# A change to a kernel

A Trainium2 kernel in raw Bass. Each change is traced through the code before it is run; then its result is given, and at the end why.

## The inputs

From the reference program:

~~~python
kernel_name = 'mk_seq_postln_d2_jaxref_r8_e5ca85'
~~~

The reference program's inputs, by name, type and shape:

~~~text
L0_attn_x: float32 [4, 512, 256]
L0_ffn_w_up_q: int32 [1024, 256]
L0_ffn_w_up_scale: float32 [1024, 4]
L0_ffn_b_up: float32 [1024]
L0_ffn_w_up_lora_a: float32 [256, 16]
L0_ffn_w_up_lora_b: float32 [16, 1024]
L0_ffn_w_down_q: int32 [256, 1024]
L0_ffn_w_down_scale: float32 [256, 16]
L0_ffn_b_down: float32 [256]
L0_ffn_w_down_lora_a: float32 [1024, 16]
L0_ffn_w_down_lora_b: float32 [16, 256]
L1_attn_W_key: float32 [64, 256]
L1_attn_W_value: float32 [64, 256]
L1_attn_W_output: float32 [256, 64]
L1_attn_W_shift: float32 [256, 256]
L1_attn_gate: float32 [256]
L1_attn_time_decay: float32 [64]
L1_attn_time_first: float32 [64]
L1_attn_ln_gamma: float32 [256]
L1_attn_ln_beta: float32 [256]
L1_ffn_gate_w: float32 [256, 8]
L1_ffn_w1: float32 [8, 256, 128]
L1_ffn_b1: float32 [8, 128]
L1_ffn_w2: float32 [8, 128, 256]
L1_ffn_b2: float32 [8, 256]
L1_ffn_shared_w1: float32 [256, 256]
L1_ffn_shared_b1: float32 [256]
L1_ffn_shared_w2: float32 [256, 256]
L1_ffn_shared_b2: float32 [256]
~~~

## The kernel

This version passes the check below. Parts that the changes do not touch are left out, as marked.

~~~python
from contextlib import ExitStack
import concourse.bass as bass
from concourse import mybir
F32 = mybir.dt.float32
F32R = mybir.dt.float32r
I32 = mybir.dt.int32
ALU = mybir.AluOpType
ACT = mybir.ActivationFunctionType
AX = mybir.AxisListType
P = 128
EPS = 1e-5
BLOCK = 64
FILLER = -3.0e38
TAKEN = 3.0e38
LN_SUMS, LN_STATS, LN_AGGR, LN_DONE = 2, 6, 10, 14
def post_ln_kernel(nc, x, up_q, up_scale, b_up, up_a, up_b, dn_q, dn_scale, b_down, dn_a, dn_b,
                   w_key, w_value, w_output, w_shift, gate, time_decay, time_first, ln_gamma,
                   ln_beta, gate_w, w1, b1, w2, b2, sw1, sb1, sw2, sb2, out):
    B, T, D = x.shape
    H = up_q.shape[0]
    R = up_a.shape[1]
    S = w_key.shape[0]
    E = gate_w.shape[1]
    DT, TT, HT = D // P, T // P, H // P
    SHT = sw1.shape[1] // P
    NU = E + SHT
    assert (D, T, S, E, w1.shape[2], B) == (256, 512, 64, 8, P, 4)
    with ExitStack() as ctx:
        def sb(name, shape, dt=F32):
            return ctx.enter_context(nc.sbuf_tensor(name, shape, dt))
        def pair(name, shape):
            return sb(name + "_hi", shape, F32R), sb(name + "_lo", shape, F32R)
        def sem(name):
            return ctx.enter_context(nc.semaphore(name))
        def f32(ap):
            return ap.bitcast(F32)
        bank = {n: ctx.enter_context(nc.psum_tensor(n, [P, 512], F32))
                for n in ("T0", "T1", "U0", "U1", "D0", "D1", "M0", "M1")}
        Tb = [bank["T0"], bank["T1"]]
        Ub = [bank["U0"], bank["U1"]]
        Db = [bank["D0"], bank["D1"]]
        Mb = [bank["M0"], bank["M1"]]
        def tok(banks, t):
            return banks[t // 2][:, (t % 2) * D:(t % 2 + 1) * D]
        ident = sb("ident", [P, P])
        up_hl = pair("up_w", [P, DT, H])
        dn_hl = pair("dn_w", [P, HT, D])
# ... lines 48 to 52 left out
        w2_hl = pair("w2_w", [P, E, D])
        sw1_hl = pair("sw1_w", [P, DT, SHT * P])
        sw2_hl = pair("sw2_w", [P, SHT, D])
        b2_hl = pair("b2_rows", [P, D])
        bup_c = sb("bup_c", [P, HT])
        b1_c = sb("b1_c", [P, NU])
        bdown_bc = sb("bdown_bc", [P, D])
        decay = sb("decay", [P, T])
        kvc = sb("kvc", [P, 4])
        stage_moe = sb("stage_moe", [P, E * T])
        stage_q = sb("stage_q", [P, HT * D + DT * H])
        stage_lora = sb("stage_lora", [P, 3 * H])
        stage_sw = sb("stage_sw", [P, 2 * T])
        def view(buf, at, *shape):
            n = shape[0] * (shape[1] if len(shape) > 1 else 1) * (shape[2] if len(shape) > 2 else 1)
            ap = buf[:, at:at + n]
            if len(shape) == 2:
                return ap.rearrange("p (a b) -> p a b", a=shape[0])
            if len(shape) == 3:
                return ap.rearrange("p (a b c) -> p a b c", a=shape[0], b=shape[1])
            return ap
        w1r = view(stage_moe, 0, E, DT, P)
        w2r = view(stage_moe, E * D, E, D)
        GB = 4
        gbc = view(stage_moe, 0, GB, T)
# ... lines 78 to 83 left out
        x2 = view(stage_q, 0, TT, D)
        x1 = view(stage_q, TT * D, TT, D)
        x1res = view(stage_q, 2 * TT * D, TT, D)
        rbuf = view(stage_q, 3 * TT * D, 2, T)
        upb = view(stage_lora, 0, H)
        dna = view(stage_lora, H, HT, P)
        dnaT = view(stage_lora, 2 * H, H)
        tanh_k = view(stage_lora, 0, T)
        ex_k = view(stage_lora, T, T)
        wkv = view(stage_lora, 2 * T, T)
        states = view(stage_lora, 3 * T, T)
        gbuf = view(stage_lora, 2 * H, 2, T)
        sw1r = view(stage_sw, 0, DT, SHT * P)
        sw2r = view(stage_sw, T, SHT, D)
        gAT = view(stage_sw, 0, T)
# ... lines 99 to 102 left out
        upa = obuf[:, 0, :].rearrange("p (t r) -> p t r", t=DT)
        dnb, upaT, gamma_bc = obuf[:, 1, :], obuf[:, 2, :], obuf[:, 3, :]
# ... lines 105 to 107 left out
        kvr = gB[:, 0:2, :].rearrange("p t c -> p (t c)")
        wor = gB[:, 2:4, :]
        gwr = sb("gwr", [P, DT, E])
        b2r = sb("b2r", [P, D])
        gate_bc = sb("gate_bc", [P, D])
        keep_bc = gate_bc
        gate_c = sb("gate_c", [P, 2 * DT])
        beta_bc = sb("beta_bc", [P, D])
        kvb = sb("kvb", [P, D])
        tdec = sb("tdec", [P, 2])
        mhalf = sb("mhalf", [P, TT])
        pad = sb("pad", [P, 1])
# ... lines 120 to 127 left out
        esum = sb("esum", [P, DT])
        erec = sb("erec", [P, DT])
        prob = sb("prob", [P, DT, D])
        PT_hl = pair("PT", [P, DT, D])
        x1T_hl = pair("x1T", [P, DT, T])
        st_hl = PT_hl[0][:].rearrange("p t d -> p (t d)")
        x3 = [x3_0, x1]
# ... lines 135 to 141 left out
        gates = sb("gates", [P, TT, E])
        gates_hi = sb("gates_hi", [P, TT, E], F32R)
        gAT_r = sb("gAT_r", [P, T], F32R)
        r_hi = [sb(f"r_hi{i}", [P, T], F32R) for i in range(2)]
        r_lo = [sb(f"r_lo{i}", [P, T], F32R) for i in range(2)]
        ysum = sb("ysum", [P, TT, D])
        stats = sb("stats", [P, TT, 6])
        mv = {n: sb(f"mv{n}", [P, TT, 2]) for n in range(1, 6)}
# ... lines 150 to 158 left out
        zeroed = sem("zeroed")
        id_ready = sem("id_ready")
        const_ready = sem("const_ready")
        fold_v = sem("fold_v")
# ... lines 163 to 175 left out
        t_ps = {n: sem(f"ps_{n}") for n in ("xT", "x1T", "x2T", "zT", "x3T")}
# ... lines 177 to 191 left out
        hid_r = sem("hid_r")
        hid_hi = sem("hid_hi")
        hid_lo = sem("hid_lo")
# ... lines 195 to 209 left out
        mhid_r = sem("mhid_r")
        mhid_g = sem("mhid_g")
        mhid_hi = sem("mhid_hi")
        mhid_lo = sem("mhid_lo")
        moe_ps = sem("moe_ps")
        LN_OF = {1: (attn_ps, Mb), 2: (ffn_ps, Db), 3: (shift_ps, Mb), 4: (out_ps, Mb),
                 5: (moe_ps, Db)}
        N_GATE, N_SOFT, N_KV = 21, 5, 3
        L0 = [("x_split",), ("xT",), ("energy",), ("softmax",), ("PT",), ("attn",),
              ("ln_stats", 1), ("ln_apply", 1), ("x1T",)]
        L1 = [("x2T",), ("shift",), ("ln_stats", 3), ("ln_apply", 3), ("zT",), ("kv",), ("wkv",),
              ("outp",), ("ln_stats", 4), ("ln_apply", 4), ("x3T",), ("logits",), ("gating",),
              ("gT",)]
        FFN = [("up", 0), ("up", 1)]
        for k in range(HT):
            FFN += [("down", k)] + ([("up", k + 2)] if k + 2 < HT else [])
        FFN += [("ln_stats", 2), ("ln_apply", 2)]
        MOE = [("eup", 0), ("eup", 1), ("gbias",)]
        for k in range(NU):
            MOE += [("edown", k)] + ([("eup", k + 2)] if k + 2 < NU else [])
        MOE += [("ln_stats", 5), ("ln_apply", 5)]
        def of(b, steps):
            return [(s[0], b, *s[1:]) for s in steps]
        def woven(main, side, at):
            res = []
            for i, s in enumerate(main):
                res.append(s)
                res += [side[n] for n, a in enumerate(at) if a == i]
            return res
        AT_L1 = [1, 2, 4, 5, 6, 7, 8, 9, 10, 11, 13, 14, 15, 17]
        AT_L0 = [2, 3, 4, 5, 7, 10, 12, 13, 20]
        AT_L0_FFN = [1, 2, 3, 4, 6, 8, 10, 11, 15]
        AT_L1_MOE = [3, 4, 6, 7, 8, 10, 11, 12, 14, 15, 18, 19, 20, 22]
        PROLOGUE = (of(0, [("x_split",), ("xT",), ("energy",)]) + [("fold_up", 0)]
                    + of(0, [("softmax",), ("PT",), ("attn",), ("ln_stats", 1)])
                    + [("fold_down", 0)] + of(0, [("ln_apply", 1), ("x1T",)]) + [("fold_l1", 0)]
                    + woven(of(0, FFN), of(1, L0), AT_L0_FFN) + [("fold_moe", 0)])
        def middle(i):
            return (woven(of(i + 1, FFN), of(i, L1), AT_L1)
                    + woven(of(i, MOE), of(i + 2, L0), AT_L0))
        LAST = (woven(of(B - 1, FFN), of(B - 2, L1), AT_L1)
                + woven(of(B - 2, MOE), of(B - 1, L1), AT_L1_MOE) + of(B - 1, MOE))
        def slot(b):
            return 1 if isinstance(b, int) and b == B - 1 else 0
        def run(eng, ops):
            for s in PROLOGUE:
                if s[0] in ops:
                    ops[s[0]](*s[1:])
            for i in range(B - 2):
                for s in middle(i):
                    if s[0] in ops:
                        ops[s[0]](*s[1:])
            for s in LAST:
                if s[0] in ops:
                    ops[s[0]](*s[1:])
        block = ctx.enter_context(nc.Block())
        @block.sync
        def _(sp):
            def load_x(b):
                sp.dma_start(xin[:], x[b].rearrange("(t p) d -> p t d", p=P)).then_inc(ld_x, 16)
            load_x(0)
            sp.dma_start(upq, up_q.rearrange("(k p) d -> p k d", p=P)).then_inc(ld_up, 16)
            sp.dma_start(ups[:], up_scale.rearrange("(k p) c -> p k c", p=P)).then_inc(ld_up, 16)
            sp.wait_ge(zeroed, 1)
            sp.dma_start(upa[:, :, 0:R], up_a.rearrange("(t p) r -> p t r", p=P)).then_inc(ld_up, 16)
            sp.dma_start(upb[0:R, :], up_b).then_inc(ld_up, 16)
            sp.dma_start(bup_c[:], b_up.rearrange("(k p) -> p k", p=P),
                         allow_slow_non_contiguous=True).then_inc(ld_up, 16)
            sp.dma_start(dnq, dn_q.rearrange("(t p) h -> p t h", p=P)).then_inc(ld_dn, 16)
            sp.dma_start(dns[:], dn_scale.rearrange("(t p) c -> p t c", p=P)).then_inc(ld_dn, 16)
            sp.dma_start(dna[:, :, 0:R], dn_a.rearrange("(k p) r -> p k r", p=P)).then_inc(ld_dn, 16)
            sp.dma_start(dnb[0:R, :], dn_b).then_inc(ld_dn, 16)
            sp.dma_start(w1r, w1.rearrange("e (t p) h -> p e t h", p=P)).then_inc(ld_moe, 16)
            sp.dma_start(w2r, w2.rearrange("e p d -> p e d")).then_inc(ld_moe, 16)
            sp.dma_start(sw1r, sw1.rearrange("(t p) h -> p t h", p=P)).then_inc(ld_moe, 16)
            sp.dma_start(sw2r, sw2.rearrange("(t p) d -> p t d", p=P)).then_inc(ld_moe, 16)
            sp.dma_start(b2r[1:1 + E, :], b2).then_inc(ld_moe, 16)
            sp.dma_start(b2r[1 + E:1 + 2 * E, :], b2).then_inc(ld_moe, 16)
            sp.dma_start(b2r[1 + 2 * E:2 + 2 * E, :], sb2.rearrange("(a d) -> a d", a=1)).then_inc(ld_moe, 16)
            sp.dma_start(b1_c[:, 0:E], b1.rearrange("e p -> p e"),
                         allow_slow_non_contiguous=True).then_inc(ld_moe, 16)
            sp.dma_start(b1_c[:, E:NU], sb1.rearrange("(k p) -> p k", p=P),
                         allow_slow_non_contiguous=True).then_inc(ld_moe, 16)
            sp.dma_start(gwr[:], gate_w.rearrange("(t p) e -> p t e", p=P)).then_inc(ld_moe, 16)
            sp.wait_ge(ln[1], LN_SUMS)
            load_x(1)
            def save(b):
                sp.wait_ge(ln[5], b * LN_DONE + LN_DONE)
                sp.dma_start(out[b].rearrange("(t p) d -> p t d", p=P), obuf[:]).then_inc(saved, 16)
            for i in range(B - 2):
                sp.wait_ge(ln[1], (i + 1) * LN_DONE + LN_SUMS)
                sp.dma_start(xin[:], x.rearrange("b (t p) d -> b p t d", p=P)[bass.ds(i + 2, 1)].rearrange("a p t d -> (a p) t d")).then_inc(ld_x, 16)
                sp.wait_ge(ln[5], i * LN_DONE + LN_DONE)
                sp.dma_start(out.rearrange("b (t p) d -> b p t d", p=P)[bass.ds(i, 1)].rearrange("a p t d -> (a p) t d"), obuf[:]).then_inc(saved, 16)
            for b in (B - 2, B - 1):
                save(b)
            sp.wait_ge(saved, 16 * (B + 1))
        @block.gpsimd
        def _(pool):
            g = nc.gpsimd
            g.memset(upa, 0.0)
            g.memset(upb, 0.0)
            g.memset(dna, 0.0)
            g.memset(dnb, 0.0)
            g.memset(b2r[:], 0.0).then_inc(zeroed, 1)
            g.memset(ident[:], 0.0).then_inc(id_ready, 1)
            pool.wait_ge(id_ready, 1)
            g.affine_select(out=ident[:], in_=ident[:], compare_op=ALU.not_equal, fill=1.0, base=0,
                            pattern=[[-1, P]], channel_multiplier=1).then_inc(id_ready, 1)
            g.memset(mhalf[:], -0.5).then_inc(const_ready, 1)
            g.memset(logit[:], FILLER).then_inc(const_ready, 1)
            def x_split(b):
                pool.wait_ge(ld_x, b * 16 + 16)
                if not (isinstance(b, int) and b < 2):
                    pool.wait_ge(shift_ps, (b - 2) * 2 + 2)
                g.tensor_copy(x_hl[0][:], xin[:]).then_inc(x_parts, 1)
                pool.wait_ge(x_parts, b * 2 + 1)
                g.tensor_tensor(x_hl[1][:], xin[:], f32(x_hl[0][:]), ALU.subtract).then_inc(x_parts, 1)
            def ln_stats(b, n):
                if n == 1:
                    pool.wait_ge(const_ready, 3)
                pool.wait_ge(ln[n], b * LN_DONE + LN_AGGR)
                g.tensor_scalar(veps[:], mv[n][:, :, 1], EPS, None, ALU.add).then_inc(ln_eps[n], 1)
                pool.wait_ge(ln_eps[n], b + 1)
                g.tensor_tensor(rstd[n][:], veps[:], mhalf[:], ALU.pow).then_inc(ln_r[n], 1)
            def bias_row(b):
                pool.wait_ge(ld_bc, 16 * 5)
                if isinstance(b, int) and b == 0:
                    pool.wait_ge(dn_lo, 4)
                else:
                    pool.wait_ge(ln[2], (b - 1) * LN_DONE + LN_SUMS)
                pool.wait_ge(ln[1], b * LN_DONE + LN_DONE)
                for t in range(TT):
                    op = g.tensor_tensor(x1res[:, t, :], x1[:, t, :], bdown_bc[:], ALU.add)
                    op.then_inc(res1, 1)
            def keep_row(b):
                pool.wait_ge(fold_a, 3)
                pool.wait_ge(fold_v, 8)
                pool.wait_ge(ln[2], b * LN_DONE + LN_DONE)
                for t in range(TT):
                    g.tensor_tensor(x2keep[:, t, :], x2[:, t, :], keep_bc[:], ALU.mult).then_inc(keep2, 1)
            def fold_moe(_):
                pool.wait_ge(ld_moe, 16 * 10)
                parts = [(gw_hl, gwr), (b2_hl, b2r), (w1_hl, w1r), (w2_hl, w2r), (sw1_hl, sw1r),
                         (sw2_hl, sw2r)]
                for n, (hl, raw) in enumerate(parts):
                    g.tensor_copy(hl[0][:], raw[:]).then_inc(wsplit, 1)
                    pool.wait_ge(wsplit, 2 * n + 1)
                    g.tensor_tensor(hl[1][:], raw[:], f32(hl[0][:]), ALU.subtract).then_inc(wsplit, 1)
            def fold_l1(_):
                pool.wait_ge(l1_ps, 2)
                g.memset(gA[:], 0.0).then_inc(const_ready, 1)
                pool.wait_ge(const_ready, 4)
                g.memset(gA[:, :, 1 + 2 * E:2 + 2 * E], 1.0).then_inc(const_ready, 1)
                g.memset(gB[:], 0.0).then_inc(const_ready, 1)
            def gT(b):
                pool.wait_ge(gT_sb, b * 3 + 1)
                for e in range(GB):
                    g.drain()
                    g.partition_broadcast(gbc[:, e, :], gAT[32 * e:32 * e + 1, :],
                                          channels=P).then_inc(g_bc, 1)
                g.drain()
            def eup(b, k):
                if k + GB < E:
                    pool.wait_ge(gT_sb, b * 3 + 2)
                    pool.wait_ge(mhid_g, b * E + k + 1)
                    g.drain()
                    g.partition_broadcast(gbc[:, k, :], gBT[32 * k:32 * k + 1, :],
                                          channels=P).then_inc(g_bc, 1)
                    g.drain()
            def ln_apply(b, n):
                if n == 1:
                    bias_row(b)
                if n == 2:
                    keep_row(b)
            run(pool, {"x_split": x_split, "ln_stats": ln_stats, "ln_apply": ln_apply, "gT": gT,
                       "eup": eup, "fold_down": fold_moe, "fold_l1": fold_l1})
        @block.scalar
        def _(act):
            a = nc.scalar
            for dst, src in ((bdown_bc, b_down), (gate_bc, gate), (gamma_bc, ln_gamma),
                             (beta_bc, ln_beta)):
                act.dma_start(dst[:], src.rearrange("(a d) -> a d", a=1).to_broadcast((P, D))).then_inc(ld_bc, 16)
            act.dma_start(gate_c[:, 0:DT], gate.rearrange("(t p) -> p t", p=P),
                          allow_slow_non_contiguous=True).then_inc(ld_bc, 16)
            act.dma_start(shr[:], w_shift.rearrange("(t p) d -> p t d", p=P)).then_inc(ld_l1, 16)
            act.dma_start(kvr[0:S, :], w_value).then_inc(ld_l1, 16)
            act.dma_start(kvr[S:2 * S, :], w_key).then_inc(ld_l1, 16)
            act.dma_start(wor[:, :, 0:S], w_output.rearrange("(t p) s -> p t s", p=P)).then_inc(ld_l1, 16)
            act.dma_start(wor[:, :, S:2 * S], w_output.rearrange("(t p) s -> p t s", p=P)).then_inc(ld_l1, 16)
            act.dma_start(tdec[0:S, 0:1], time_decay.rearrange("(s a) -> s a", a=1)).then_inc(ld_l1, 16)
            act.dma_start(tdec[S:2 * S, 0:1], time_first.rearrange("(s a) -> s a", a=1)).then_inc(ld_l1, 16)
            def turned(name, hl, b):
                for t in range(DT):
                    act.wait_ge(t_ps[name], b * DT + t + 1)
                    a.activation(hl[0][:, t, :], Tb[t][:], ACT.Copy).then_inc(t_hi[name], 1)
            def softmax(b):
                act.wait_ge(soft_v, b * N_SOFT + 2)
                for i in range(DT):
                    a.activation(prob[:, i, :], Mb[0][:, i * D:(i + 1) * D], ACT.Exp, bias=nmx[:, i:i + 1],
                                 accum_out=esum[:, i:i + 1]).then_inc(soft_e, 1)
            def PT(b):
                act.wait_ge(PT_ps, b + 1)
                a.activation(PT_hl[0][:].rearrange("p t d -> p (t d)"), Mb[1][:], ACT.Copy).then_inc(PT_hi, 1)
            def fold_up(_):
                act.wait_ge(lora_t, 1)
                a.activation(upaT[:], Db[1][:, 0:D], ACT.Copy).then_inc(lora_sb, 1)
                for i in range(2):
                    act.wait_ge(lora_t, 2 + i)
                    a.activation(dnaT[:, i * 512:(i + 1) * 512], Ub[i][:], ACT.Copy).then_inc(lora_sb, 1)
                for n in range(4):
                    act.wait_ge(up_ps, n + 1)
                    a.activation(up_hl[0][:, n // 2, (n % 2) * 512:(n % 2 + 1) * 512], (Db + Ub)[n][:],
                                 ACT.Copy).then_inc(up_hi, 1)
            def fold_down(_):
                for n in range(4):
                    act.wait_ge(dn_ps, n + 1)
                    a.activation(dn_hl[0][:, 2 * n:2 * n + 2, :].rearrange("p k d -> p (k d)"),
                                 (Db + Ub)[n][:], ACT.Copy).then_inc(dn_hi, 1)
                act.wait_ge(ld_bc, 16 * 5)
                a.activation(gate_bc[:], gate_bc[:], ACT.Tanh, scale=0.5).then_inc(fold_a, 1)
                a.activation(gate_c[:, DT:2 * DT], gate_c[:, 0:DT], ACT.Tanh, scale=0.5).then_inc(fold_a, 1)
                act.wait_ge(ld_l1, 16 * 7)
                a.activation(tdec[:, 1:2], tdec[:, 0:1], ACT.Exp).then_inc(fold_a, 1)
            def fold_l1(_):
                act.wait_ge(l1_ps, 1)
                a.activation(sh_hl[0][:].rearrange("p t d -> p (t d)"), Mb[0][:], ACT.Copy).then_inc(l1_hi, 1)
                act.wait_ge(l1_ps, 2)
                a.activation(kv_hl[0][:].rearrange("p t d -> p (t d)"), Mb[1][:, 0:D], ACT.Copy).then_inc(l1_hi, 1)
                a.activation(wo_hl[0][:], Mb[1][:, D:2 * D], ACT.Copy).then_inc(l1_hi, 1)
            def up(b, k):
                act.wait_ge(hid_ps, b * HT + k + 1)
                a.activation(rbuf[:, k % 2, :], Ub[k % 2][:], ACT.Relu, bias=bup_c[:, k:k + 1]).then_inc(hid_r, 1)
                act.wait_ge(hid_r, b * HT + k + 1)
                a.activation(r_hi[k % 2][:], rbuf[:, k % 2, :], ACT.Copy).then_inc(hid_hi, 1)
            def kv(b):
                act.wait_ge(kv_ps, b + 1)
                a.activation(tanh_k[S:2 * S, :], Mb[0][S:2 * S, :], ACT.Tanh, bias=kvc[S:2 * S, 1:2],
                             scale=0.5).then_inc(kv_act, 1)
                act.wait_ge(kv_act, b * 2 + 1)
                a.activation(ex_k[0:S, :], tanh_k[S:2 * S, :], ACT.Exp, bias=kvc[S:2 * S, 2:3],
                             scale=kvc[S:2 * S, 2:3]).then_inc(kv_act, 1)
            def states_hi(b):
                act.wait_ge(kv_v, b * N_KV + 2)
                a.activation(st_hl[0:S, :], states[0:S, :], ACT.Copy).then_inc(st_hi, 1)
            def gating(b):
                act.wait_ge(gate_v, b * N_GATE + 11)
                a.activation(gexp[:], gexp[:], ACT.Exp).then_inc(gate_e, 1)
            def gT(b):
                act.wait_ge(gT_ps, b * 2 + 1)
                a.activation(gAT, Tb[0][:], ACT.Copy).then_inc(gT_sb, 1)
                act.wait_ge(gT_ps, b * 2 + 2)
                a.activation(gBT, Tb[1][:], ACT.Copy).then_inc(gT_sb, 1)
                a.activation(gAT_r[:], Tb[0][:], ACT.Copy).then_inc(gT_sb, 1)
            def eup(b, k):
                act.wait_ge(mhid_ps, b * NU + k + 1)
                a.activation(rbuf[:, k % 2, :], Ub[k % 2][:], ACT.Gelu, bias=b1_c[:, k:k + 1]).then_inc(mhid_r, 1)
                if k < E:
                    act.wait_ge(mhid_g, b * E + k + 1)
                    src = gbuf
                else:
                    act.wait_ge(mhid_r, b * NU + k + 1)
                    src = rbuf
                a.activation(r_hi[k % 2][:], src[:, k % 2, :], ACT.Copy).then_inc(mhid_hi, 1)
            run(act, {
                "xT": lambda b: turned("xT", xT_hl, b), "x1T": lambda b: turned("x1T", x1T_hl, b),
                "x2T": lambda b: turned("x2T", x2T_hl, b), "zT": lambda b: turned("zT", zT_hl, b),
# ... lines 477 to 480 left out
        def _(dve):
            v = nc.vector
            v.memset(pad[:], 0.0).then_inc(saved, 16)
            v.memset(decay[:], 1.0).then_inc(const_ready, 1)
            def turned(name, hl, b):
                for t in range(DT):
                    dve.wait_ge(t_hi[name], b * DT + t + 1)
                    v.tensor_tensor(hl[1][:, t, :], Tb[t][:], f32(hl[0][:, t, :]), ALU.subtract).then_inc(t_lo[name], 1)
            def ln_stats(b, n):
                ready, banks = LN_OF[n]
                res = {1: xin, 2: x1res, 3: x2keep, 4: x2, 5: x3[slot(b)]}[n]
# ... lines 492 to 507 left out
            def ln_apply(b, n):
                dst = {1: x1, 2: x2, 3: z, 4: x3[slot(b)], 5: obuf}[n]
                if n == 5:
                    dve.wait_ge(saved, b * 16 + 16)
                dve.wait_ge(ln_r[n], b + 1)
                for t in range(TT):
                    v.tensor_scalar(dst[:, t, :], ysum[:, t, :], mv[n][:, t, 0:1], rstd[n][:, t:t + 1],
                                    ALU.subtract, ALU.mult).then_inc(ln[n], 1)
            def softmax(b):
                base = b * N_SOFT
                dve.wait_ge(energy_ps, b + 1)
                v.tensor_reduce(mx[:], Mb[0][:].rearrange("p (i j) -> p i j", i=DT), AX.X, ALU.max).then_inc(soft_v, 1)
                dve.wait_ge(soft_v, base + 1)
                v.tensor_scalar(nmx[:], mx[:], -1.0, None, ALU.mult).then_inc(soft_v, 1)
                dve.wait_ge(soft_e, b * DT + DT)
                v.reciprocal(erec[:], esum[:]).then_inc(soft_v, 1)
                dve.wait_ge(soft_v, base + 3)
                for i in range(DT):
                    v.tensor_scalar(prob[:, i, :], prob[:, i, :], erec[:, i:i + 1], None, ALU.mult).then_inc(soft_v, 1)
            def PT(b):
                dve.wait_ge(PT_hi, b + 1)
                v.tensor_tensor(PT_hl[1][:].rearrange("p t d -> p (t d)"), Mb[1][:],
                                f32(PT_hl[0][:]).rearrange("p t d -> p (t d)"), ALU.subtract).then_inc(PT_lo, 1)
            def dequant(dst, q, scale, n):
                v.scalar_tensor_tensor(
                    out=dst.rearrange("p k (c j) -> p (k c) j", j=BLOCK),
                    in0=q.rearrange("p k (c j) -> p (k c) j", j=BLOCK), scalar=-7.5,
                    in1=scale[:].rearrange("p k (c a) -> p (k c) a", a=1).to_broadcast((P, n, BLOCK)),
                    op0=ALU.add, op1=ALU.mult).then_inc(fold_v, 1)
            def fold_up(_):
                dve.wait_ge(ld_up, 16 * 5)
                dequant(wq, upq, ups, HT * D // BLOCK)
                for n in range(4):
                    dst = (slice(None), n // 2, slice((n % 2) * 512, (n % 2 + 1) * 512))
                    dve.wait_ge(up_hi, n + 1)
                    v.tensor_tensor(up_hl[1][dst], (Db + Ub)[n][:], f32(up_hl[0][dst]), ALU.subtract).then_inc(up_lo, 1)
            def fold_down(_):
                dve.wait_ge(ld_dn, 16 * 4)
                dequant(wqd, dnq, dns, DT * H // BLOCK)
                for n in range(4):
                    dve.wait_ge(dn_hi, n + 1)
                    v.tensor_tensor(dn_hl[1][:, 2 * n:2 * n + 2, :].rearrange("p k d -> p (k d)"), (Db + Ub)[n][:],
                                    f32(dn_hl[0][:, 2 * n:2 * n + 2, :]).rearrange("p k d -> p (k d)"),
                                    ALU.subtract).then_inc(dn_lo, 1)
                dve.wait_ge(fold_a, 2)
                v.tensor_scalar(gate_c[:, 0:DT], gate_c[:, DT:2 * DT], 0.5, 0.5, ALU.mult, ALU.add).then_inc(fold_v, 1)
                v.tensor_scalar(keep_bc[:], gate_bc[:], -0.5, 0.5, ALU.mult, ALU.add).then_inc(fold_v, 1)
                dve.wait_ge(ld_l1, 16 * 7)
                dve.wait_ge(fold_v, 4)
                for t in range(DT):
                    v.tensor_scalar(shr[:, t, :], shr[:, t, :], gate_c[:, t:t + 1], None, ALU.mult).then_inc(fold_v, 1)
                v.tensor_tensor(kvb[:], kvr[:], beta_bc[:], ALU.mult).then_inc(fold_v, 1)
                v.tensor_tensor(kvr[:], kvr[:], gamma_bc[:], ALU.mult).then_inc(fold_v, 1)
                dve.wait_ge(fold_v, 8)
                v.tensor_reduce(kvc[:, 0:1], kvb[:], AX.X, ALU.add).then_inc(fold_v, 1)
                dve.wait_ge(fold_v, 9)
                v.tensor_scalar(kvc[:, 1:2], kvc[:, 0:1], 0.5, None, ALU.mult).then_inc(fold_v, 1)
                dve.wait_ge(fold_a, 3)
                v.tensor_scalar(kvc[:, 2:3], tdec[:, 1:2], -0.5, None, ALU.mult).then_inc(fold_v, 1)
                dve.wait_ge(const_ready, 3)
                v.tensor_scalar(decay[0:S, :], decay[0:S, :], tdec[0:S, 1:2], None, ALU.mult).then_inc(fold_v, 1)
            def fold_l1(_):
                dve.wait_ge(l1_hi, 1)
                v.tensor_tensor(sh_hl[1][:].rearrange("p t d -> p (t d)"), Mb[0][:],
                                f32(sh_hl[0][:]).rearrange("p t d -> p (t d)"), ALU.subtract).then_inc(l1_lo, 1)
                dve.wait_ge(l1_hi, 3)
                v.tensor_tensor(kv_hl[1][:].rearrange("p t d -> p (t d)"), Mb[1][:, 0:D],
                                f32(kv_hl[0][:]).rearrange("p t d -> p (t d)"), ALU.subtract).then_inc(l1_lo, 1)
                v.tensor_tensor(wo_hl[1][:], Mb[1][:, D:2 * D], f32(wo_hl[0][:]), ALU.subtract).then_inc(l1_lo, 1)
            def up(b, k):
                dve.wait_ge(hid_hi, b * HT + k + 1)
                v.tensor_tensor(r_lo[k % 2][:], rbuf[:, k % 2, :], f32(r_hi[k % 2][:]), ALU.subtract).then_inc(hid_lo, 1)
            def recur(b):
                dve.wait_ge(kv_act, b * 2 + 2)
                if isinstance(b, int) and b == 0 or True:
                    dve.wait_ge(fold_v, 12)
                v.scalar_tensor_tensor(out=wkv[0:S, :], in0=Mb[0][0:S, :], scalar=kvc[0:S, 0:1],
                                       in1=ex_k[0:S, :], op0=ALU.add, op1=ALU.mult).then_inc(kv_v, 1)
                dve.wait_ge(kv_v, b * N_KV + 1)
                v.tensor_tensor_scan(states[0:S, :], decay[0:S, :], wkv[0:S, :], 0.0, ALU.mult, ALU.add).then_inc(kv_v, 1)
                dve.wait_ge(st_hi, b + 1)
                v.tensor_tensor(st_hl[S:2 * S, :], states[0:S, :], f32(st_hl[0:S, :]), ALU.subtract).then_inc(kv_v, 1)
            def gating(b):
                base, n = b * N_GATE, [0]
                def step(op):
                    op.then_inc(gate_v, 1)
                    n[0] += 1
                def settle():
                    dve.wait_ge(gate_v, base + n[0])
# ... lines 597 to 626 left out
                while n[0] < N_GATE:
                    step(v.memset(pad[:], 0.0))
            def eup(b, k):
                src = rbuf
                if k < E:
                    dve.wait_ge(mhid_r, b * NU + k + 1)
                    dve.wait_ge(g_bc, b * E + k + 1)
                    v.tensor_tensor(gbuf[:, k % 2, :], rbuf[:, k % 2, :], gbc[:, k % GB, :], ALU.mult).then_inc(mhid_g, 1)
                    src = gbuf
                dve.wait_ge(mhid_hi, b * NU + k + 1)
                v.tensor_tensor(r_lo[k % 2][:], src[:, k % 2, :], f32(r_hi[k % 2][:]), ALU.subtract).then_inc(mhid_lo, 1)
            run(dve, {
                "xT": lambda b: turned("xT", xT_hl, b), "x1T": lambda b: turned("x1T", x1T_hl, b),
                "x2T": lambda b: turned("x2T", x2T_hl, b), "zT": lambda b: turned("zT", zT_hl, b),
# ... lines 641 to 644 left out
        def _(pe):
            mm = nc.tensor.matmul
            def three(dst, w_hl, m_hl, cols, rows, first, last):
                for i, (w, m) in enumerate(((0, 0), (0, 1), (1, 0))):
                    op = mm(dst, w_hl[w][cols], m_hl[m][rows], start=first and i == 0,
                            stop=last and i == 2, skip_group_check=True)
                return op
            def turn(src, name, after, b, count):
                for t in range(DT):
                    for c in range(TT):
                        if t == 0:
                            pe.wait_ge(after, b * count + count - TT + c + 1)
                        op = nc.tensor.transpose(Tb[t][:, c * P:(c + 1) * P], src[:, c, t * P:(t + 1) * P], ident[:])
                    op.then_inc(t_ps[name], 1)
            def xT(b):
                pe.wait_ge(id_ready, 2)
                pe.wait_ge(ld_x, b * 16 + 16)
                for t in range(DT):
                    for c in range(TT):
                        op = nc.tensor.transpose(Tb[t][:, c * P:(c + 1) * P], xin[:, c, t * P:(t + 1) * P], ident[:])
                    op.then_inc(t_ps["xT"], 1)
            def energy(b):
                pe.wait_ge(x_parts, b * 2 + 2)
                for i in range(DT):
                    for c in range(TT):
                        op = three(Mb[0][:, i * D:(i + 1) * D], x_hl, x_hl, (slice(None), c, slice(i * P, (i + 1) * P)),
                                   (slice(None), c, slice(None)), c == 0, c == TT - 1)
                op.then_inc(energy_ps, 1)
            def PT(b):
                pe.wait_ge(soft_v, b * N_SOFT + 5)
                for j in range(DT):
                    for i in range(DT):
                        op = nc.tensor.transpose(Mb[1][:, j * D + i * P:j * D + (i + 1) * P],
                                                 prob[:, i, j * P:(j + 1) * P], ident[:])
                op.then_inc(PT_ps, 1)
            def attn(b):
                pe.wait_ge(PT_lo, b + 1)
                pe.wait_ge(t_lo["xT"], b * DT + DT)
                for c in range(TT):
                    for j in range(DT):
                        op = three(tok(Mb, c), xT_hl, PT_hl, (slice(None), j, slice(c * P, (c + 1) * P)),
                                   (slice(None), j, slice(None)), j == 0, j == DT - 1)
                    if c % 2:
                        op.then_inc(attn_ps, 1)
# ... lines 689 to 709 left out
            def fold_down(_):
                pe.wait_ge(fold_v, 2)
                for n in range(4):
# ... lines 713 to 722 left out
                    op.then_inc(dn_ps, 1)
            def fold_l1(_):
                pe.wait_ge(ln[1], LN_SUMS)
                pe.wait_ge(fold_v, 8)
                for t in range(DT):
                    for e in range(DT):
# ... lines 729 to 735 left out
                op.then_inc(l1_ps, 1)
            def x1T(b):
                turn(x1, "x1T", ln[1], b, LN_DONE)
            def up(b, k):
                if k == 0:
                    pe.wait_ge(dn_lo, 4)
                    pe.wait_ge(t_lo["x1T"], b * DT + DT)
                for t in range(DT):
                    op = three(Ub[k % 2][:], up_hl, x1T_hl, (slice(None), t, slice(k * P, (k + 1) * P)),
                               (slice(None), t, slice(None)), t == 0, t == DT - 1)
                op.then_inc(hid_ps, 1)
            def down_of(k, hl, first, last):
                for c in range(TT):
                    op = three(tok(Db, c), (r_hi[k % 2], r_lo[k % 2]), hl, (slice(None), slice(c * P, (c + 1) * P)),
                               (slice(None), k if hl is not sw2_hl else k - E, slice(None)), first and c % 2 == 0, last)
                    if last and c % 2:
                        op.then_inc(moe_ps if hl is not dn_hl else ffn_ps, 1)
            def down(b, k):
                pe.wait_ge(hid_lo, b * HT + k + 1)
                down_of(k, dn_hl, k == 0, k == HT - 1)
            def x2T(b):
                turn(x2, "x2T", ln[2], b, LN_DONE)
            def shift(b):
                pe.wait_ge(l1_lo, 3)
                pe.wait_ge(t_lo["x2T"], b * DT + DT)
                for c in range(TT):
                    s = (c + TT // 2) % TT
                    for t in range(DT):
                        op = three(tok(Mb, c), x2T_hl, sh_hl, (slice(None), t, slice(s * P, (s + 1) * P)),
                                   (slice(None), t, slice(None)), t == 0, t == DT - 1)
                    if c % 2:
                        op.then_inc(shift_ps, 1)
            def zT(b):
                turn(z, "zT", ln[3], b, LN_DONE)
            def kv(b):
                pe.wait_ge(t_lo["zT"], b * DT + DT)
                for t in range(DT):
                    op = three(Mb[0][:], kv_hl, zT_hl, (slice(None), t, slice(None)), (slice(None), t, slice(None)),
                               t == 0, t == DT - 1)
                op.then_inc(kv_ps, 1)
            def outp(b):
                pe.wait_ge(kv_v, b * N_KV + 3)
                for c in range(TT):
                    for n in range(2):
                        op = mm(tok(Mb, c), st_hl[:, c * P:(c + 1) * P], wo_hl[n][:], start=n == 0, stop=n == 1,
                                skip_group_check=True)
                    if c % 2:
                        op.then_inc(out_ps, 1)
            def x3T(b):
                turn(x3[slot(b)], "x3T", ln[4], b, LN_DONE)
            def logits(b):
                pe.wait_ge(wsplit, 12)
                pe.wait_ge(t_lo["x3T"], b * DT + DT)
                for c in range(TT):
                    for t in range(DT):
                        op = three(Mb[1][:, c * E:(c + 1) * E], x3T_hl[slot(b)], gw_hl,
                                   (slice(None), t, slice(c * P, (c + 1) * P)), (slice(None), t, slice(None)),
                                   t == 0, t == DT - 1)
                op.then_inc(logit_ps, 1)
            def gT(b):
                pe.wait_ge(gate_v, b * N_GATE + N_GATE)
                for n, src in enumerate((gA, gB)):
                    for c in range(TT):
                        op = nc.tensor.transpose(Tb[n][:, c * P:(c + 1) * P], src[:, c, :], ident[:])
                    op.then_inc(gT_ps, 1)
            def eup(b, k):
                if k == 0:
                    pe.wait_ge(wsplit, 12)
                w, cols = (w1_hl, (slice(None), k)) if k < E else (sw1_hl, (slice(None),))
                for t in range(DT):
                    at = (*cols, t, slice(None)) if k < E else (slice(None), t, slice((k - E) * P, (k - E + 1) * P))
                    op = three(Ub[k % 2][:], w, x3T_hl[slot(b)], at, (slice(None), t, slice(None)), t == 0, t == DT - 1)
                op.then_inc(mhid_ps, 1)
            def gbias(b):
                pe.wait_ge(gT_sb, b * 3 + 3)
                pe.wait_ge(ln[2], (b + 1) * LN_DONE + LN_SUMS) if not (isinstance(b, int) and b == B - 1) else \
                    pe.wait_ge(ln[5], (b - 1) * LN_DONE + LN_SUMS)
                for c in range(TT):
                    for n in range(2):
                        mm(tok(Db, c), gAT_r[:, c * P:(c + 1) * P], b2_hl[n][:], start=n == 0 and c % 2 == 0, stop=False,
                           skip_group_check=True)
            def edown(b, k):
                pe.wait_ge(mhid_lo, b * NU + k + 1)
                down_of(k, w2_hl if k < E else sw2_hl, False, k == NU - 1)
            run(pe, {"xT": xT, "energy": energy, "PT": PT, "attn": attn, "fold_up": fold_up, "fold_down": fold_down,
                     "fold_l1": fold_l1, "x1T": x1T, "up": up, "down": down, "x2T": x2T, "shift": shift, "zT": zT,
                     "kv": kv, "outp": outp, "x3T": x3T, "logits": logits, "gT": gT, "eup": eup, "gbias": gbias,
                     "edown": edown})
_INS = ["L0_attn_x", "L0_ffn_w_up_q", "L0_ffn_w_up_scale", "L0_ffn_b_up", "L0_ffn_w_up_lora_a",
# ... lines 825 to 830 left out
def kernel(**inputs):
# ... lines 832 to 836 left out
    for name in _INS:
        a = np.ascontiguousarray(inputs[name])
        arrays[f"in_{name}"] = a
        args.append(nc.dram_tensor(f"in_{name}", a.shape, mybir.dt.from_np(a.dtype), kind="ExternalInput").ap())
    shape = inputs["L0_attn_x"].shape
    args.append(nc.dram_tensor("out_x", shape, F32, kind="ExternalOutput").ap())
# ... lines 843 to 846 left out
~~~

## The check

Each version is built for the chip and then run in the instruction-level simulator with its race detector on. The run must end, and the outputs must be finite and agree with the reference within bounds. A version can fail by a data race, a semaphore race, a deadlock, NaN or inf, wrong values, a read of memory that it has not written, or a refusal by the build. The simulator fills memory that was never written with NaN and refuses most reads of bytes that still belong to an earlier tile.

## Change 1, to the kernel above

~~~diff
--- before.py
+++ after.py
@@ -10,6 +10,7 @@
 P = 128
 EPS = 1e-5
 BLOCK = 64
+RING = 3
 FILLER = -3.0e38
 TAKEN = 3.0e38
 LN_SUMS, LN_STATS, LN_AGGR, LN_DONE = 2, 6, 10, 14
@@ -84,7 +85,7 @@
         x2 = view(stage_q, 0, TT, D)
         x1 = view(stage_q, TT * D, TT, D)
         x1res = view(stage_q, 2 * TT * D, TT, D)
-        rbuf = view(stage_q, 3 * TT * D, 2, T)
+        r_01 = view(stage_q, 3 * TT * D, 2, T)
         upb = view(stage_lora, 0, H)
         dna = view(stage_lora, H, HT, P)
         dnaT = view(stage_lora, 2 * H, H)
@@ -92,7 +93,7 @@
         ex_k = view(stage_lora, T, T)
         wkv = view(stage_lora, 2 * T, T)
         states = view(stage_lora, 3 * T, T)
-        gbuf = view(stage_lora, 2 * H, 2, T)
+        rbuf = [r_01[:, 0, :], r_01[:, 1, :], view(stage_lora, 2 * H, T)]
         sw1r = view(stage_sw, 0, DT, SHT * P)
         sw2r = view(stage_sw, T, SHT, D)
         gAT = view(stage_sw, 0, T)
@@ -113,7 +114,6 @@
         keep_bc = gate_bc
         gate_c = sb("gate_c", [P, 2 * DT])
         beta_bc = sb("beta_bc", [P, D])
-        kvb = sb("kvb", [P, D])
         tdec = sb("tdec", [P, 2])
         mhalf = sb("mhalf", [P, TT])
         pad = sb("pad", [P, 1])
@@ -128,6 +128,7 @@
         esum = sb("esum", [P, DT])
         erec = sb("erec", [P, DT])
         prob = sb("prob", [P, DT, D])
+        kvb = prob[:, 0, :]
         PT_hl = pair("PT", [P, DT, D])
         x1T_hl = pair("x1T", [P, DT, T])
         st_hl = PT_hl[0][:].rearrange("p t d -> p (t d)")
@@ -142,8 +143,8 @@
         gates = sb("gates", [P, TT, E])
         gates_hi = sb("gates_hi", [P, TT, E], F32R)
         gAT_r = sb("gAT_r", [P, T], F32R)
-        r_hi = [sb(f"r_hi{i}", [P, T], F32R) for i in range(2)]
-        r_lo = [sb(f"r_lo{i}", [P, T], F32R) for i in range(2)]
+        r_hi = [sb(f"r_hi{i}", [P, T], F32R) for i in range(RING)]
+        r_lo = [sb(f"r_lo{i}", [P, T], F32R) for i in range(RING)]
         ysum = sb("ysum", [P, TT, D])
         stats = sb("stats", [P, TT, 6])
         mv = {n: sb(f"mv{n}", [P, TT, 2]) for n in range(1, 6)}
@@ -220,14 +221,23 @@
         L1 = [("x2T",), ("shift",), ("ln_stats", 3), ("ln_apply", 3), ("zT",), ("kv",), ("wkv",),
               ("outp",), ("ln_stats", 4), ("ln_apply", 4), ("x3T",), ("logits",), ("gating",),
               ("gT",)]
-        FFN = [("up", 0), ("up", 1)]
-        for k in range(HT):
-            FFN += [("down", k)] + ([("up", k + 2)] if k + 2 < HT else [])
-        FFN += [("ln_stats", 2), ("ln_apply", 2)]
-        MOE = [("eup", 0), ("eup", 1), ("gbias",)]
-        for k in range(NU):
-            MOE += [("edown", k)] + ([("eup", k + 2)] if k + 2 < NU else [])
-        MOE += [("ln_stats", 5), ("ln_apply", 5)]
+        def units(b, up, down, n, before=(), after=()):
+            res = [(up, b, k) for k in range(LAG)] + list(before)
+            for k in range(n):
+                res += ([(up, b, k + LAG)] if k + LAG < n else []) + [(down, b, k)]
+            return res
+        LAG = 2
+        def dense(f, m):
+            res = units(f, "up", "down", HT) if f is not None else []
+            if m is not None:
+                rest = units(m, "eup", "edown", NU, before=[("gbias", m)])
+                if f is not None:
+                    res = res[:-2] + [rest[0], res[-2], rest[1], res[-1], ("ln_stats", f, 2), ("ln_apply", f, 2)]
+                    rest = rest[LAG:]
+                res += rest + [("ln_stats", m, 5), ("ln_apply", m, 5)]
+            else:
+                res += [("ln_stats", f, 2), ("ln_apply", f, 2)]
+            return res
         def of(b, steps):
             return [(s[0], b, *s[1:]) for s in steps]
         def woven(main, side, at):
@@ -236,19 +246,22 @@
                 res.append(s)
                 res += [side[n] for n, a in enumerate(at) if a == i]
             return res
-        AT_L1 = [1, 2, 4, 5, 6, 7, 8, 9, 10, 11, 13, 14, 15, 17]
-        AT_L0 = [2, 3, 4, 5, 7, 10, 12, 13, 20]
-        AT_L0_FFN = [1, 2, 3, 4, 6, 8, 10, 11, 15]
-        AT_L1_MOE = [3, 4, 6, 7, 8, 10, 11, 12, 14, 15, 18, 19, 20, 22]
-        PROLOGUE = (of(0, [("x_split",), ("xT",), ("energy",)]) + [("fold_up", 0)]
-                    + of(0, [("softmax",), ("PT",), ("attn",), ("ln_stats", 1)])
-                    + [("fold_down", 0)] + of(0, [("ln_apply", 1), ("x1T",)]) + [("fold_l1", 0)]
-                    + woven(of(0, FFN), of(1, L0), AT_L0_FFN) + [("fold_moe", 0)])
+        PLAN = {
+            "start": [("x_split", 0), ("xT", 0), ("energy", 0), ("fold_up", 0), ("softmax", 0), ("PT", 0),
+                      ("attn", 0), ("ln_stats", 0, 1), ("fold_down", 0), ("ln_apply", 0, 1), ("x1T", 0),
+                      ("fold_l1", 0)],
+            "first": [0, 1, 3, 4, 5, 7, 9, 11, 16],
+            "L1": [0, 2, 3, 4, 6, 7, 9, 10, 11, 13, 14, 15, 17, 22],
+            "L0": [20, 21, 24, 25, 27, 30, 32, 33, 39],
+            "L1_last": [19, 20, 22, 23, 24, 26, 27, 29, 30, 31, 33, 34, 35, 37],
+            "moe": 12,
+        }
+        PROLOGUE = PLAN["start"] + woven(dense(0, None), of(1, L0), PLAN["first"])
+        PROLOGUE.insert(len(PLAN["start"]) + PLAN["moe"], ("fold_moe", 0))
         def middle(i):
-            return (woven(of(i + 1, FFN), of(i, L1), AT_L1)
-                    + woven(of(i, MOE), of(i + 2, L0), AT_L0))
-        LAST = (woven(of(B - 1, FFN), of(B - 2, L1), AT_L1)
-                + woven(of(B - 2, MOE), of(B - 1, L1), AT_L1_MOE) + of(B - 1, MOE))
+            return woven(dense(i + 1, i), of(i, L1) + of(i + 2, L0), PLAN["L1"] + PLAN["L0"])
+        LAST = (woven(dense(B - 1, B - 2), of(B - 2, L1) + of(B - 1, L1), PLAN["L1"] + PLAN["L1_last"])
+                + dense(None, B - 1))
         def slot(b):
             return 1 if isinstance(b, int) and b == B - 1 else 0
         def run(eng, ops):
@@ -307,15 +320,13 @@
         @block.gpsimd
         def _(pool):
             g = nc.gpsimd
-            g.memset(upa, 0.0)
-            g.memset(upb, 0.0)
-            g.memset(dna, 0.0)
-            g.memset(dnb, 0.0)
-            g.memset(b2r[:], 0.0).then_inc(zeroed, 1)
             g.memset(ident[:], 0.0).then_inc(id_ready, 1)
             pool.wait_ge(id_ready, 1)
             g.affine_select(out=ident[:], in_=ident[:], compare_op=ALU.not_equal, fill=1.0, base=0,
                             pattern=[[-1, P]], channel_multiplier=1).then_inc(id_ready, 1)
+            for zero in (upa, upb, dna, dnb, b2r[:]):
+                op = g.memset(zero, 0.0)
+            op.then_inc(zeroed, 1)
             g.memset(mhalf[:], -0.5).then_inc(const_ready, 1)
             g.memset(logit[:], FILLER).then_inc(const_ready, 1)
             def x_split(b):
@@ -383,7 +394,7 @@
                 if n == 2:
                     keep_row(b)
             run(pool, {"x_split": x_split, "ln_stats": ln_stats, "ln_apply": ln_apply, "gT": gT,
-                       "eup": eup, "fold_down": fold_moe, "fold_l1": fold_l1})
+                       "eup": eup, "fold_moe": fold_moe, "fold_l1": fold_l1})
         @block.scalar
         def _(act):
             a = nc.scalar
@@ -439,9 +450,9 @@
                 a.activation(wo_hl[0][:], Mb[1][:, D:2 * D], ACT.Copy).then_inc(l1_hi, 1)
             def up(b, k):
                 act.wait_ge(hid_ps, b * HT + k + 1)
-                a.activation(rbuf[:, k % 2, :], Ub[k % 2][:], ACT.Relu, bias=bup_c[:, k:k + 1]).then_inc(hid_r, 1)
+                a.activation(rbuf[k % RING], Ub[k % 2][:], ACT.Relu, bias=bup_c[:, k:k + 1]).then_inc(hid_r, 1)
                 act.wait_ge(hid_r, b * HT + k + 1)
-                a.activation(r_hi[k % 2][:], rbuf[:, k % 2, :], ACT.Copy).then_inc(hid_hi, 1)
+                a.activation(r_hi[k % RING][:], rbuf[k % RING], ACT.Copy).then_inc(hid_hi, 1)
             def kv(b):
                 act.wait_ge(kv_ps, b + 1)
                 a.activation(tanh_k[S:2 * S, :], Mb[0][S:2 * S, :], ACT.Tanh, bias=kvc[S:2 * S, 1:2],
@@ -462,15 +473,14 @@
                 a.activation(gBT, Tb[1][:], ACT.Copy).then_inc(gT_sb, 1)
                 a.activation(gAT_r[:], Tb[0][:], ACT.Copy).then_inc(gT_sb, 1)
             def eup(b, k):
+                r = (HT + k) % RING
                 act.wait_ge(mhid_ps, b * NU + k + 1)
-                a.activation(rbuf[:, k % 2, :], Ub[k % 2][:], ACT.Gelu, bias=b1_c[:, k:k + 1]).then_inc(mhid_r, 1)
+                a.activation(rbuf[r], Ub[k % 2][:], ACT.Gelu, bias=b1_c[:, k:k + 1]).then_inc(mhid_r, 1)
                 if k < E:
                     act.wait_ge(mhid_g, b * E + k + 1)
-                    src = gbuf
                 else:
                     act.wait_ge(mhid_r, b * NU + k + 1)
-                    src = rbuf
-                a.activation(r_hi[k % 2][:], src[:, k % 2, :], ACT.Copy).then_inc(mhid_hi, 1)
+                a.activation(r_hi[r][:], rbuf[r], ACT.Copy).then_inc(mhid_hi, 1)
             run(act, {
                 "xT": lambda b: turned("xT", xT_hl, b), "x1T": lambda b: turned("x1T", x1T_hl, b),
                 "x2T": lambda b: turned("x2T", x2T_hl, b), "zT": lambda b: turned("zT", zT_hl, b),
@@ -556,10 +566,10 @@
                 dve.wait_ge(fold_v, 4)
                 for t in range(DT):
                     v.tensor_scalar(shr[:, t, :], shr[:, t, :], gate_c[:, t:t + 1], None, ALU.mult).then_inc(fold_v, 1)
-                v.tensor_tensor(kvb[:], kvr[:], beta_bc[:], ALU.mult).then_inc(fold_v, 1)
+                v.tensor_tensor(kvb, kvr[:], beta_bc[:], ALU.mult).then_inc(fold_v, 1)
                 v.tensor_tensor(kvr[:], kvr[:], gamma_bc[:], ALU.mult).then_inc(fold_v, 1)
                 dve.wait_ge(fold_v, 8)
-                v.tensor_reduce(kvc[:, 0:1], kvb[:], AX.X, ALU.add).then_inc(fold_v, 1)
+                v.tensor_reduce(kvc[:, 0:1], kvb, AX.X, ALU.add).then_inc(fold_v, 1)
                 dve.wait_ge(fold_v, 9)
                 v.tensor_scalar(kvc[:, 1:2], kvc[:, 0:1], 0.5, None, ALU.mult).then_inc(fold_v, 1)
                 dve.wait_ge(fold_a, 3)
@@ -576,7 +586,8 @@
                 v.tensor_tensor(wo_hl[1][:], Mb[1][:, D:2 * D], f32(wo_hl[0][:]), ALU.subtract).then_inc(l1_lo, 1)
             def up(b, k):
                 dve.wait_ge(hid_hi, b * HT + k + 1)
-                v.tensor_tensor(r_lo[k % 2][:], rbuf[:, k % 2, :], f32(r_hi[k % 2][:]), ALU.subtract).then_inc(hid_lo, 1)
+                r = k % RING
+                v.tensor_tensor(r_lo[r][:], rbuf[r], f32(r_hi[r][:]), ALU.subtract).then_inc(hid_lo, 1)
             def recur(b):
                 dve.wait_ge(kv_act, b * 2 + 2)
                 if isinstance(b, int) and b == 0 or True:
@@ -627,14 +638,13 @@
                 while n[0] < N_GATE:
                     step(v.memset(pad[:], 0.0))
             def eup(b, k):
-                src = rbuf
+                r = (HT + k) % RING
                 if k < E:
                     dve.wait_ge(mhid_r, b * NU + k + 1)
                     dve.wait_ge(g_bc, b * E + k + 1)
-                    v.tensor_tensor(gbuf[:, k % 2, :], rbuf[:, k % 2, :], gbc[:, k % GB, :], ALU.mult).then_inc(mhid_g, 1)
-                    src = gbuf
+                    v.tensor_tensor(rbuf[r], rbuf[r], gbc[:, k % GB, :], ALU.mult).then_inc(mhid_g, 1)
                 dve.wait_ge(mhid_hi, b * NU + k + 1)
-                v.tensor_tensor(r_lo[k % 2][:], src[:, k % 2, :], f32(r_hi[k % 2][:]), ALU.subtract).then_inc(mhid_lo, 1)
+                v.tensor_tensor(r_lo[r][:], rbuf[r], f32(r_hi[r][:]), ALU.subtract).then_inc(mhid_lo, 1)
             run(dve, {
                 "xT": lambda b: turned("xT", xT_hl, b), "x1T": lambda b: turned("x1T", x1T_hl, b),
                 "x2T": lambda b: turned("x2T", x2T_hl, b), "zT": lambda b: turned("zT", zT_hl, b),
@@ -740,19 +750,21 @@
                 if k == 0:
                     pe.wait_ge(dn_lo, 4)
                     pe.wait_ge(t_lo["x1T"], b * DT + DT)
+                if k >= 2:
+                    pe.wait_ge(hid_r, b * HT + k - 1)
                 for t in range(DT):
                     op = three(Ub[k % 2][:], up_hl, x1T_hl, (slice(None), t, slice(k * P, (k + 1) * P)),
                                (slice(None), t, slice(None)), t == 0, t == DT - 1)
                 op.then_inc(hid_ps, 1)
-            def down_of(k, hl, first, last):
+            def down_of(k, r, hl, first, last):
                 for c in range(TT):
-                    op = three(tok(Db, c), (r_hi[k % 2], r_lo[k % 2]), hl, (slice(None), slice(c * P, (c + 1) * P)),
+                    op = three(tok(Db, c), (r_hi[r], r_lo[r]), hl, (slice(None), slice(c * P, (c + 1) * P)),
                                (slice(None), k if hl is not sw2_hl else k - E, slice(None)), first and c % 2 == 0, last)
                     if last and c % 2:
                         op.then_inc(moe_ps if hl is not dn_hl else ffn_ps, 1)
             def down(b, k):
                 pe.wait_ge(hid_lo, b * HT + k + 1)
-                down_of(k, dn_hl, k == 0, k == HT - 1)
+                down_of(k, k % RING, dn_hl, k == 0, k == HT - 1)
             def x2T(b):
                 turn(x2, "x2T", ln[2], b, LN_DONE)
             def shift(b):
@@ -801,6 +813,10 @@
             def eup(b, k):
                 if k == 0:
                     pe.wait_ge(wsplit, 12)
+                if k >= 2:
+                    pe.wait_ge(mhid_r, b * NU + k - 1)
+                elif not (isinstance(b, int) and b == B - 1):
+                    pe.wait_ge(hid_r, (b + 1) * HT + HT - 1 + k)
                 w, cols = (w1_hl, (slice(None), k)) if k < E else (sw1_hl, (slice(None),))
                 for t in range(DT):
                     at = (*cols, t, slice(None)) if k < E else (slice(None), t, slice((k - E) * P, (k - E + 1) * P))
@@ -816,7 +832,7 @@
                            skip_group_check=True)
             def edown(b, k):
                 pe.wait_ge(mhid_lo, b * NU + k + 1)
-                down_of(k, w2_hl if k < E else sw2_hl, False, k == NU - 1)
+                down_of(k, (HT + k) % RING, w2_hl if k < E else sw2_hl, False, k == NU - 1)
             run(pe, {"xT": xT, "energy": energy, "PT": PT, "attn": attn, "fold_up": fold_up, "fold_down": fold_down,
                      "fold_l1": fold_l1, "x1T": x1T, "up": up, "down": down, "x2T": x2T, "shift": shift, "zT": zT,
                      "kv": kv, "outp": outp, "x3T": x3T, "logits": logits, "gT": gT, "eup": eup, "gbias": gbias,
~~~

### Trace

1. Hunks in order.
 - `RING = 3` is new.
 - `r_01` takes over the old two-slot `rbuf` in stage_q. `gbuf` goes, and `rbuf` becomes three slots, the third at stage_lora 2H.
 - `kvb` moves into `prob[:, 0, :]`.
 - `r_hi`/`r_lo` get three buffers each.
 - FFN/MOE lists become `units`, `LAG` and `dense`; the AT lists become `PLAN`; `fold_moe` gets its own position.
 - Pool: ident is built before the zero memsets, and the key `fold_moe` is renamed.
 - ACT/DVE: `up` and `eup` use ring slots, and the gate multiply is in place.
 - PE: new `hid_r`/`mhid_r` waits, and `down_of` gets slot `r`.

2. Constants. `fold_up` on ACT copies four 512-wide pieces for DT = 2, so H = 1024 and HT = 8. `sw1r` fills DT·SHT·P in the first T = 512 columns of stage_sw, since `sw2r` starts at T. So SHT = 2 and NU = 10. Old FFN length is 2+8+6+2 = 18, matching the largest AT_L1 of 17. Old MOE length is 23, matching the largest AT_L1_MOE of 22.

3. Ring slots. FFN unit k uses k%3, MOE unit k uses (8+k)%3. FFN 6, 7 use slots 0, 1 and eup 0, 1, 2 use 2, 0, 1. MOE unit 9 uses 17%3 = 2, and the next FFN starts at 0. Is slot k%3 free when ACT writes unit k? PE issues up(k) after down(k-3), and down(k-3) waited `hid_lo >= b*HT + (k-3) + 1`, so DVE's read of `rbuf` is over. The Trainium skill's TensorE page says matmuls complete in program order, so `hid_ps` for k also proves down(k-3) has read `r_hi` and `r_lo`. Closed. In `dense(None, B-1)`, eup 0 reuses slot 2 straight after edown 9, which PE has already passed; the same argument closes it.

4. Ub banks. up(2) now precedes down(0). It overwrites Ub[0], which ACT reads in Relu(0). `pe.wait_ge(hid_r, b * HT + k - 1)` gives 1 for b=0, k=2, exactly unit 0's Relu. For eup 0 beside FFN b+1: `(b + 1) * HT + HT - 1 + k` = 15 for b=0, the Relu of unit 6, last user of Ub[0]. For k=1 it is 16, unit 7. For eup 2, `mhid_r >= 1` is Gelu 0. Counts are right.

5. `kvb` in `prob`. DVE writes it in fold_down, after DVE's PT(0) waited `PT_hi`, which follows `PT_ps`, so PE has read `prob`. The next Exp follows `soft_v`, incremented by DVE after `dve.wait_ge(fold_v, 9)` saw the reduce finish. Closed. fold_down is printed here for DVE; PE parts are left out.

6. Third `rbuf` slot overlays `dnaT` (stage_lora 2H to 2H+512). `states` ends at 4T = 2048 = 2H, so there is no overlap. The PE reader of `dnaT` is in omitted fold lines, not guessed at; `up(0, 0)` waits `dn_lo >= 4`, after fold products. Net SBUF growth is 2·2 KiB minus 1 KiB = 3 KiB per partition; the total cannot be formed.

7. Pool start. The five memsets precede `zeroed`, incremented by the last. The increment shows the last one's completion on all cores, and Pool's strict FIFO per core then gives the completion of the earlier four. Apart from its own `wsplit`, `fold_moe` waits on `ld_moe` only and is not in a cycle with the loads.

8. Positions in `dense(1, 0)`. `units` for FFN gives: 0 up0, 1 up1, 2 up2, 3 down0, 4 up3, 5 down1, 6 up4, 7 down2, 8 up5, 9 down3, 10 up6, 11 down4, 12 up7, 13 down5, then down6, down7. After splicing: 14 eup0, 15 down6, 16 eup1, 17 down7, 18 ln_stats 2, 19 ln_apply 2, 20 gbias, 21 eup2, 22 edown0, and on to 40 ln_apply 5.

9. Prologue weave. energy(1) sits after index 3, down0, which waits `hid_lo >= 1`; DVE issues that after its fold_l1 reads of Mb and finishes in FIFO order. xT(1) after index 1 follows up0's wait on `t_lo["x1T"]`, so Tb is free. Closed.

10. Middle weave for i=0. L1 has 14 steps and `PLAN["L1"]` 14 numbers: x2T 0, shift 2, ln_stats 3, ln_apply 4, zT 6, kv 7, wkv 9, outp 10, ln_stats 11, ln_apply 13, x3T 14, logits 15, gating 17, gT 22. `woven` appends the main step before the side steps of its index. So does eup(0,0) find its inputs? It multiplies `x3T_hl[0]` at index 14, while x3T(0) comes after index 14. No PE wait covers it: `wsplit >= 12` and `hid_r >= 15` only. It therefore reads `x3T_hl` before that batch's value exists. The storage of `x3T_hl` is in left-out lines, so whether the bytes are unwritten or stale is not shown.

11. Does the gate chain progress? PE at index 20 runs gbias(0): `pe.wait_ge(gT_sb, b * 3 + 3)` needs 3. `gT_sb` is incremented only by ACT's gT, which waits `gT_ps >= 1`. `gT_ps` comes from PE's gT(0), placed after index 22 on the same in-order stream, behind gbias. PE waits on itself through ACT.

12. DVE is caught earlier. At index 14, eup(0,0) does `dve.wait_ge(g_bc, 1)`. Pool's gT gives that after `gT_sb >= 1`, from ACT's gT, from PE's gT, which waits `gate_v >= 21`. DVE's gating sits at index 17, behind the stuck eup. ACT's eup(0,0) waits `mhid_g >= 1` from the same DVE step, so ACT stops too. Old order had gT(0) at the end of FFN, before eup0. The cycle holds on every schedule.

13. Further on: xT(2) lands after 21 and gT(0) after 22, both in Tb, with no PE wait on `t_lo["xT"]` between. That would be a bank race, but PE never reaches it because of gbias.

14. Ranking. Ring and bank counts hold. The certain fault is the cycle DVE eup(0,0) → `g_bc` → gT → `gate_v` → DVE gating, with PE's gbias a second cycle. The early `x3T_hl` read could surface first as unwritten memory or NaN if its bytes are fresh, which the printed lines do not settle. The forecast is a hang in the first middle round.

Verdict before the run: it deadlocks (chance of passing: 3 in 100).

### Result

The version read memory that it had not written, or went out of bounds.

~~~text
RuntimeError: Attempt to read data for sbuf tensor x3T_hi (id: 65) accessed memory that's uninitialized
~~~

## Trying a fix

Step 10 found it: `x3T_hi` is read by `eup(0, 0)` at index 14, before x3T. The repair must put all of L1(m), gT included, at indices at most 13 of `PLAN["L1"]`, which also removes the cycles of steps 11 and 12.

~~~diff
--- before.py
+++ after.py
@@ -252,5 +252,5 @@
                       ("fold_l1", 0)],
             "first": [0, 1, 3, 4, 5, 7, 9, 11, 16],
-            "L1": [0, 2, 3, 4, 6, 7, 9, 10, 11, 13, 14, 15, 17, 22],
+            "L1": [0, 1, 2, 3, 4, 5, 6, 7, 8, 9, 10, 11, 12, 13],
             "L0": [20, 21, 24, 25, 27, 30, 32, 33, 39],
             "L1_last": [19, 20, 22, 23, 24, 26, 27, 29, 30, 31, 33, 34, 35, 37],
~~~

All 14 L1 steps now precede `eup(m, 0)`, in `middle` and in `LAST`, so `x3T_hl` and `gbc` exist, and gT fills `gT_sb` before gbias. x2T still follows `up0`, whose wait frees Tb; xT at 21 follows gbias, so the gate copies are read. LN pairs sharing `ysum` stay apart. The risk is an alias in left-out lines, or a race in the prologue or in the last weave that this read hid. A pass is likely. Chance of passing: 82 in 100.

The patched version passed the check.

The run confirms the new placement under this check, though the patched version was not run on a chip. The "must" above is too strong: moving the `eup` steps and gbias behind gT, with the numbers in `PLAN` changed to fit, would also have restored the order. The patch cures the fault by order alone: no wait is added, and the rings, `dense` and the early `eup` steps stay. It gives up placing L1's last steps beside `down6`, `down7` and the first expert units. `PLAN["L1_last"]` needs no such mend, since its batch's `eup` steps come later, in `dense(None, B - 1)`.

## Why change 1 failed

The deciding rule is from the code: each engine issues the woven list in order, and a read of another engine's result is safe only behind a wait or a barrier that implies its producer. PE's `eup` has no wait on x3T. Before the change, all of L1(i) was woven into FFN(i + 1), ahead of MOE(i), so the wait in `logits` covered it. A chip would be harmed too (not run): leftover bytes would feed the matmul, then DVE would stop.

The trace in hindsight. Step 10 found the true fault but left open whether the bytes were unwritten or stale, because the storage of `x3T_hl` was left out. The message settles that.

Step 12 is right that DVE would be caught at an earlier index than PE's gbias, but step 14 wrongly ranked the hang ahead of the read. In `eup`, DVE waits `mhid_r` before `g_bc`. `mhid_r` needs `mhid_ps`, which PE increments on the last of the very matmuls that read `x3T_hl`. The bad read is thus upstream of the `g_bc` wait, and its own two waits do not depend on the cycle. So the read comes first.

The cycles of steps 11 and 12 are real, and so by the printed order is step 13's Tb overwrite; none was reached. The patched version has none of them: gT follows index 13, ahead of eup0, gbias at 20 and xT at 21, and gbias waits `gT_sb >= 3` for batch 0.

To carry over. When separate step lists are merged and placed by index, check for every batch that each producer, here x3T and gT, precedes its first consumer on each engine. If a read without its wait, of memory that was never written, feeds a later deadlock, rank the read first.
